# A change to a kernel

A Trainium2 kernel in Tile for eight cores. Each change is traced through the code before it is run; then its result is given, and at the end why.

## The inputs

From the reference program:

~~~python
kernel_name = 'mk_adj_preln_d2_adj_r2_8a7747'
~~~

The reference program's inputs, by name, type and shape, before any split over the cores:

~~~text
x: bfloat16 [1354, 128]
adj: bfloat16 [1354, 1354]
L0_gnn_weight: bfloat16 [128, 128]
L0_gnn_bias: bfloat16 [128]
L1_gnn_Wq: bfloat16 [1024, 128]
L1_gnn_Wk: bfloat16 [1024, 128]
L1_gnn_Wv: bfloat16 [1024, 128]
L1_gnn_Wo: bfloat16 [128, 1024]
~~~

## The kernel

This version passes the check below.

~~~python
import math
import concourse.bass as bass
from concourse import mybir, bass_isa
from concourse.masks import make_identity
BF = mybir.dt.bfloat16
F32 = mybir.dt.float32
AF = mybir.ActivationFunctionType
OP = mybir.AluOpType
AX = mybir.AxisListType
ET = mybir.EngineType
N = 1354
D = 128
H = 8
NT = 11
TAIL = N - 128 * (NT - 1)
HPC = 16
GPC = HPC * N
R = 170
GP = R * 128
QC = 452
AC = 339
ATMAX = 0.5 * math.log(1.996 / 0.004)
SCALE = D ** -0.5
QKMAX = 20.0
QKLIM = (QKMAX / SCALE) ** 2
SUMLO, SUMHI = math.exp(-5.0), math.exp(30.0)
def input_shard_spec():
    return {}
def tsz(t):
    return 128 if t < NT - 1 else TAIL
def kernel(tc, ins, outs):
    nc = tc.nc
    x, adj = ins["x"], ins["adj"]
    W, bias = ins["L0_gnn_weight"], ins["L0_gnn_bias"]
    Wo = ins["L1_gnn_Wo"]
    out = outs[0]
    V_, S_, P_, T_ = nc.vector, nc.scalar, nc.gpsimd, nc.tensor
    pid = nc.sync.partition_id()
    r0 = nc.sync.snap(pid * 169 + (pid // 4), min_val=0, max_val=1184)
    off = nc.sync.snap((pid % 4) * 32, min_val=0, max_val=96)
    off_p = (nc.gpsimd.partition_id() % 4) * 32
    off_a = (nc.scalar.partition_id() % 4) * 32
    import contextlib
    with contextlib.ExitStack() as es:
        cs = es.enter_context(tc.sbuf_pool(name="cs", bufs=1))
        ps = es.enter_context(tc.psum_pool(name="ps", bufs=2))
        dr = es.enter_context(tc.tile_pool(name="dr", bufs=1, space=bass.MemoryType.DRAM))
        es2 = contextlib.ExitStack()
        pr = es2.enter_context(tc.sbuf_pool(name="pr", bufs=1))
        def pS(dtype=F32):
            if dtype is F32:
                return ps.tile([128, 3, 512], F32, name="S", tag="S")
            return ps.tile([128, 3072], BF, name="Sb", tag="S")
        def pA(dtype=F32):
            if dtype is F32:
                return ps.tile([128, 512], F32, name="A", tag="A")
            return ps.tile([128, 1024], BF, name="Ab", tag="A")
        es.enter_context(tc.manual_schedule(engines={ET.PE, ET.Activation, ET.DVE, ET.Pool, ET.SP}))
        xo = cs.tile([128, 2, D], BF, name="xo")
        V_.memset(xo[:], 0.0)
        Ws = cs.tile([128, D], BF, name="Ws")
        nc.scalar.dma_start(out=Ws[:], in_=W[:, :])
        brow = cs.tile([128, D], BF, name="brow")
        nc.scalar.dma_start(out=brow[:], in_=bias[:].partition_broadcast(128))
        wraw = {}
        def load_w(nm, eng):
            w = pr.tile([128, H, D], BF, name="w" + nm)
            pat = "(h j) d -> j h d" if nm == "v" else "(j h) d -> j h d"
            eng.dma_start(out=w[:], in_=ins["L1_gnn_W" + nm][:, :].rearrange(pat, h=H))
            wraw[nm] = w
        load_w("k", nc.scalar)
        load_w("q", nc.scalar)
        S_.preload_act_table_set("natural_log_exp_and_others")
        nc.sync.dma_start(out=xo[:, 0, :], in_=x[bass.ds(r0, 128), :])
        nc.sync.dma_start(out=xo[0:42, 1, :], in_=x[bass.ds(r0 + 128, 42), :])
        ao = pr.tile([128, 2, N], BF, name="ao")
        nc.sync.dma_start(out=ao[:, 0, :], in_=adj[bass.ds(r0, 128), :])
        nc.sync.dma_start(out=ao[0:42, 1, :], in_=adj[bass.ds(r0 + 128, 42), :])
        ad = pr.tile([128, NT, N], BF, name="ad")
        for c0 in range(0, N, 384):
            c1 = min(c0 + 384, N)
            nc.sync.dma_start(out=ad[:, 0:10, c0:c1], in_=adj[0:1280, c0:c1].rearrange("(t p) m -> p t m", p=128))
            nc.sync.dma_start(out=ad[0:TAIL, 10, c0:c1], in_=adj[1280:N, c0:c1])
        ident = cs.tile([128, 128], BF, name="ident")
        make_identity(nc, ident[:])
        hp = cs.tile([128, 4], F32, name="hp")
        P_.memset(hp[:], 0.5)
        xt = cs.tile([128, 2, D + 2], BF, name="xt")
        P_.memset(xt[:], 0.0)
        sup = cs.tile([128, 2, D], F32, name="sup")
        P_.memset(sup[:], 0.0)
        lnb = cs.tile([128, 1], F32, name="lnb")
        P_.memset(lnb[:], -20.0 * math.log(2.0))
        eps = cs.tile([128, 1], F32, name="eps")
        P_.memset(eps[:], 1e-5)
        wo = cs.tile([128, 128, H], BF, name="wo")
        qT = cs.tile([128, HPC, QC], BF, name="qT")
        kT = cs.tile([128, HPC, N], BF, name="kT")
        E = cs.tile([128, NT, 3 * QC], BF, name="E")
        mcol = cs.tile([128, 1], F32, name="mcol")
        bnd = cs.tile([128, 8], F32, name="bnd")
        Vt = cs.tile([128, HPC, NT, 32], BF, name="Vt")
        P_.memset(E[:, :, N:], 1.0)
        P_.memset(qT[:, :, 450:452], 0.0)
        dq0 = {nm: dr.tile([H, 24 * 128], BF, name="d0" + nm) for nm in "qk"}
        dv0 = dr.tile([24 * 128, H], BF, name="dv0")
        dq = {nm: dr.tile([H, GP], BF, name="d" + nm) for nm in "qk"}
        dvn = dr.tile([GP, H], BF, name="dvn")
        dO = dr.tile([18, GP + 96], BF, name="dO")
        mrow = cs.tile([1, 4], F32, name="mrow")
        P_.memset(mrow[:], 0.0)
        P_.memset(mrow[:, 0:1], 1.0)
        P_.memset(mcol[:], 1.0)
        fill = cs.tile([18, 128], BF, name="fill")
        P_.memset(fill[:], 0.0)
        P_.memset(bnd[:], 0.0)
        dm = dr.tile([4, 1], F32, name="dm")
        nc.sync.dma_start(out=dm[:, :].rearrange("a b -> b a"), in_=mrow[:])
        nc.sync.dma_start(out=mcol[0:1, :], in_=dm[bass.ds(pid % 4, 1), :])
        nc.sync.dma_start(out=dO[:, 0:96], in_=fill[:, 0:96])
        nc.sync.dma_start(out=dO[:, 96 + GPC:GP + 96], in_=fill[:, 0:GP - GPC])
        def late_setup():
            P_.memset(Vt[:], 0.0)
            P_.memset(Vt[:, :, :, 8:9], 1.0)
        _c = [0]
        def col(n=2, dt=F32):
            _c[0] += 1
            return cs.tile([128, n], dt, name=f"c{_c[0]}")
        def div(o, a, b):
            q = col(a.shape[1])
            V_.reciprocal(q[:], b[:])
            V_.tensor_mul(o[:], a[:], q[:])
        blocks = ((0, 128), (128, R))
        junk = cs.tile([128, D], F32, name="junk")
        junk2 = cs.tile([128, D], F32, name="junk2")
        bn2, bnv, bt, b0, b1, bth, bf_, y2, y21, zc = [col(1) for _ in range(10)]
        V_.scalar_tensor_tensor(junk2[:], brow[:], 1.0, brow[:], OP.mult, OP.mult, accum_out=bn2[:])
        P_.tensor_tensor(bnv[:], bn2[:], hp[:, 0:1], OP.pow)
        P_.tensor_scalar_max(bnv[:], bnv[:], 1e-15)
        st = cs.tile([128, 2, 6], F32, name="st")
        mv = cs.tile([128, 2, 2], F32, name="mv")
        g = cs.tile([128, 2, D], BF, name="g")
        for b in range(2):
            V_.bn_stats(st[:, b, :], xo[:, b, :])
        for b in range(2):
            V_.bn_aggr(mv[:, b, :], st[:, b, :])
        for b in range(2):
            V_.tensor_scalar(g[:, b, :], xo[:, b, :], mv[:, b, 0:1], 0.0, OP.subtract, OP.max)
        ve, rve, sg, xn2, r, xn = [col() for _ in range(6)]
        V_.tensor_scalar_add(ve[:], mv[:, :, 1], 1e-5)
        V_.reciprocal(rve[:], ve[:])
        pW = pA(BF)
        T_.transpose(pW[:, 0:128], Ws[:], ident[:])
        WT = cs.tile([128, D], BF, name="WT")
        S_.activation(WT[:], pW[:, 0:128], AF.Copy)
        S_.activation(bt[:], bnv[:], AF.Exp, scale=-2.0)
        pg = pA(BF)
        for b in range(2):
            T_.transpose(pg[:, b * 128:b * 128 + 128], g[:, b, :], ident[:])
        gT = cs.tile([128, 256], BF, name="gT")
        V_.tensor_copy(gT[:], pg[:, 0:256])
        for b in range(2):
            S_.activation(junk[:], g[:, b, :], AF.Square, accum_out=sg[:, b:b + 1])
        Gp = pA()
        for b in range(2):
            T_.matmul(Gp[:, 160 * b:160 * b + 128], lhsT=gT[:, b * 128:b * 128 + 128], rhs=WT[:], start=True, stop=True)
        P_.tensor_tensor(r[:], rve[:], hp[:, 0:2], OP.pow)
        V_.tensor_mul(xn2[:], sg[:], rve[:])
        V_.tensor_scalar(b0[:], bt[:], -1.0, 1.0, OP.mult, OP.add)
        V_.tensor_scalar_add(b1[:], bt[:], 1.0)
        V_.tensor_scalar_max(xn2[:], xn2[:], 1e-30)
        P_.tensor_tensor(xn[:], xn2[:], hp[:, 0:2], OP.pow)
        gq = col()
        for b in range(2):
            S_.activation(junk[:], Gp[:, 160 * b:160 * b + 128], AF.Square, accum_out=gq[:, b:b + 1])
        div(bth, b0, b1)
        V_.tensor_scalar_min(bth[:], bth[:], 0.996)
        mxn2, mxn, imx, dh2, k0 = [col() for _ in range(5)]
        V_.tensor_mul(mxn2[:], gq[:], rve[:])
        V_.tensor_scalar_max(mxn2[:], mxn2[:], 1e-30)
        P_.tensor_tensor(mxn[:], mxn2[:], hp[:, 0:2], OP.pow)
        load_w("v", nc.gpsimd)
        div(bf_, bth, bnv)
        V_.tensor_mul(y2[:], bth[:], bth[:])
        hbr = cs.tile([128, D], F32, name="hbr")
        V_.tensor_scalar_mul(hbr[:], brow[:], bf_[:])
        V_.tensor_scalar_add(y21[:], y2[:], 1.0)
        aoT = pr.tile([128, 16, R], BF, name="aoT")
        ao_p = []
        def ao_flip(b):
            p = pS(BF)
            pv = p[:].rearrange("p (t c) -> p t c", c=256)
            kk = (128, 42)[b]
            for c in range(8):
                m0 = 169 * c + c // 4 + 128 * b
                T_.transpose(pv[0:kk, c, 0:128], ao[:, 0, m0:m0 + kk], ident[:])
                T_.transpose(pv[0:kk, c, 128:R], ao[0:42, 1, m0:m0 + kk], ident[0:42, 0:42])
            ao_p.append(pv)
        ao_flip(0)
        def artanh2(src, cap):
            nd, ln, o = col(4), col(4), col()
            V_.tensor_scalar(nd[:, 0:2], src, cap, 1.0, OP.min, OP.add)
            V_.tensor_scalar(nd[:, 2:4], src, cap, 1.0, OP.min, OP.subtract)
            V_.tensor_scalar_mul(nd[:, 2:4], nd[:, 2:4], -1.0)
            S_.activation(ln[:], nd[:], AF.Ln)
            V_.tensor_sub(o[:], ln[:, 0:2], ln[:, 2:4])
            return o
        at1 = artanh2(xn[:], 0.99999988)
        div(k0, at1, xn)
        s2, tt, t1, t0, al, k1 = [col() for _ in range(6)]
        V_.tensor_mul(s2[:], mxn[:], k0[:])
        S_.activation(tt[:], s2[:], AF.Exp, scale=-1.0)
        zb = cs.tile([128, 1], BF, name="zb")
        V_.scalar_tensor_tensor(junk2[:], WT[:], 1.0, hbr[:], OP.mult, OP.mult, accum_out=zc[:])
        V_.reciprocal(imx[:], mxn[:])
        V_.tensor_copy(zb[:], zc[:])
        for b in range(2):
            T_.matmul(Gp[:, 160 * b + 128:160 * b + 129], lhsT=gT[:, b * 128:b * 128 + 128], rhs=zb[:], start=True, stop=True,
                      skip_group_check=True)
        ao_flip(1)
        V_.tensor_scalar(t0[:], tt[:], -1.0, 1.0, OP.mult, OP.add)
        V_.tensor_scalar_add(t1[:], tt[:], 1.0)
        div(al, t0, t1)
        V_.tensor_scalar_min(al[:], al[:], 0.996)
        dsrc = Gp[:, 0:320].rearrange("p (b c) -> p b c", c=160)[:, :, 128]
        V_.scalar_tensor_tensor(dh2[:], dsrc, 2.0, r[:], OP.mult, OP.mult)
        V_.tensor_mul(k1[:], imx[:], dh2[:])
        xy2, x2, Ap, Q, q_, P1, u_, w_, den, rd, rd2, am = [col() for _ in range(12)]
        V_.tensor_mul(xy2[:], al[:], k1[:])
        V_.tensor_mul(x2[:], al[:], al[:])
        V_.tensor_mul(am[:], al[:], imx[:])
        V_.tensor_scalar_add(Ap[:], xy2[:], y21[:])
        V_.tensor_scalar(Q[:], x2[:], -1.0, 1.0, OP.mult, OP.add)
        V_.scalar_tensor_tensor(q_[:], x2[:], y2[:], xy2[:], OP.mult, OP.add)
        V_.tensor_mul(P1[:], Ap[:], al[:])
        V_.tensor_mul(u_[:], Ap[:], xy2[:])
        V_.tensor_scalar(den[:], q_[:], 1.0, 1e-15, OP.add, OP.max)
        V_.tensor_mul(P1[:], P1[:], P1[:])
        V_.scalar_tensor_tensor(w_[:], Q[:], y2[:], u_[:], OP.mult, OP.add)
        V_.reciprocal(rd[:], den[:])
        V_.tensor_mul(w_[:], w_[:], Q[:])
        V_.tensor_mul(rd2[:], rd[:], rd[:])
        h2, hn, ac, bc, ihn, ra = [col() for _ in range(6)]
        V_.tensor_add(h2[:], P1[:], w_[:])
        V_.tensor_mul(h2[:], h2[:], rd2[:])
        V_.tensor_scalar_max(h2[:], h2[:], 1e-30)
        def warm(n):
            p = pA()
            for _ in range(n):
                T_.matmul(p[:, 0:512], lhsT=ident[:], rhs=ao[:, 0, 0:512], start=True, stop=True)
        def e_step(t):
            m = tsz(t)
            p = pS(BF)
            for n in range(NT):
                k = tsz(n)
                T_.transpose(p[0:m, n * 128:n * 128 + k], ad[0:k, n, t * 128:t * 128 + m], ident[0:k, 0:k])
            S_.activation(E[0:m, t, 0:N], p[0:m, 0:N], AF.Exp, scale=2.0)
        S_.activation(aoT[:, 0:8, :], ao_p[0][:, 0:8, 0:R], AF.Copy)
        S_.activation(hn[:], h2[:], AF.Ln, scale=float(2.0 ** 40))
        S_.activation(hn[:], hn[:], AF.Exp, scale=0.5, bias=lnb[:])
        V_.tensor_mul(ac[:], Ap[:], am[:])
        V_.tensor_mul(rd2[:], r[:], rd[:])
        V_.tensor_mul(ac[:], ac[:], rd2[:])
        V_.tensor_mul(bc[:], Q[:], rd[:])
        V_.tensor_scalar_mul(ac[:], ac[:], 0.5)
        V_.tensor_scalar_mul(bc[:], bc[:], 0.5)
        at2_ = artanh2(hn[:], 0.996)
        e_step(0)
        V_.reciprocal(ihn[:], hn[:])
        V_.tensor_mul(ra[:], at2_[:], ihn[:])
        V_.tensor_mul(ac[:], ac[:], ra[:])
        V_.tensor_mul(xt[:, :, D], bc[:], ra[:])
        for b, (c0, c1) in enumerate(blocks):
            V_.tensor_scalar_mul(xt[0:c1 - c0, b, 0:D], Gp[0:c1 - c0, 160 * b:160 * b + 128], ac[0:c1 - c0, b:b + 1])
        xe = cs.tile([128, 8, 2 * (D + 2)], BF, name="xe")
        with tc.collective(replica_groups=[list(range(8))], shared_outs=[xe[:]], sems=1) as cc:
            (recv,) = cc.sems
            cc.remote_dma_broadcast_einops(xe[:], xt[:].rearrange("p b f -> p (b f)"), remote_sem=recv,
                                           repeat="R p f -> S p R f")
            nc.gpsimd.dma_start(out=wo[:], in_=Wo[:, :].rearrange("o (j h) -> o j h", h=H))
            cc.wait_inc(recv, 16, acquire=[xe[:]])
        wT = {}
        def flip(nm):
            w = pr.tile([128, H * 128], BF, name="wT" + nm)
            p = pA(BF)
            for h in range(H):
                T_.transpose(p[:, h * 128:h * 128 + 128], wraw[nm][:, h, :], ident[:])
            V_.tensor_copy(w[:], p[:])
            wT[nm] = w
        V_.tensor_copy(aoT[0:42, 8:16, :], ao_p[1][0:42, 0:8, 0:R])
        e_step(1)
        e_step(2)
        flip("k")
        flip("q")
        warm(4)
        sp = pA()
        xv = xe[:].rearrange("p c (b f) -> p c b f", b=2)
        for b, (c0, c1) in enumerate(blocks):
            i_ = 0
            for bb in range(2):
                for c in range(8):
                    kk = 128 if bb == 0 else (42 if c in (3, 7) else 41)
                    T_.matmul(sp[0:c1 - c0, 160 * b:160 * b + D + 1], lhsT=aoT[0:kk, 8 * bb + c, c0:c1],
                              rhs=xv[0:kk, c, bb, 0:D + 1], start=(i_ == 0), stop=(i_ == 15))
                    i_ += 1
        spc = col()
        for b, n_ in ((0, 128), (1, 42)):
            V_.tensor_copy(spc[0:n_, b:b + 1], sp[0:n_, 160 * b + D:160 * b + D + 1])
        for b, n_ in ((0, 128), (1, 42)):
            V_.scalar_tensor_tensor(sup[0:n_, b, :], hbr[0:n_, :], spc[0:n_, b:b + 1], sp[0:n_, 160 * b:160 * b + D],
                                    OP.mult, OP.add)
        s4, n4 = col(4), col(4)
        for b in range(2):
            S_.activation(junk[:], sup[:, b, :], AF.Square, accum_out=s4[:, b:b + 1])
        rsu = cs.tile([128, 2, D], F32, name="rsu")
        for b in range(2):
            V_.scalar_tensor_tensor(junk2[:], sup[:, b, :], 0.0, sup[:, b, :], OP.max, OP.mult, accum_out=s4[:, 2 + b:3 + b])
        V_.tensor_scalar_max(rsu[:], sup[:], 0.0)
        V_.tensor_scalar_max(s4[:], s4[:], 1e-30)
        P_.tensor_tensor(n4[:], s4[:], hp[:], OP.pow)
        late_setup()
        flip("v")
        e_step(3)
        warm(2)
        e_step(4)
        warm(2)
        f2, n2, c2, tq, u0, u1, i4 = [col() for _ in range(7)]
        V_.reciprocal(i4[:], n4[:, 0:2])
        V_.scalar_tensor_tensor(f2[:], n4[:, 0:2], ATMAX, i4[:], OP.min, OP.mult)
        V_.tensor_mul(n2[:], f2[:], n4[:, 2:4])
        V_.tensor_scalar_max(n2[:], n2[:], 1e-15)
        S_.activation(tq[:], n2[:], AF.Exp, scale=-2.0)
        e_step(5)
        warm(2)
        e_step(6)
        warm(2)
        V_.reciprocal(c2[:], n2[:])
        V_.tensor_mul(c2[:], c2[:], f2[:])
        V_.tensor_scalar(u0[:], tq[:], -1.0, 1.0, OP.mult, OP.add)
        V_.tensor_scalar_add(u1[:], tq[:], 1.0)
        div(u0, u0, u1)
        V_.scalar_tensor_tensor(c2[:], u0[:], 0.996, c2[:], OP.min, OP.mult)
        x1 = cs.tile([128, 2, D], F32, name="x1")
        for b in range(2):
            V_.scalar_tensor_tensor(x1[:, b, :], rsu[:, b, :], c2[:, b:b + 1], xo[:, b, :], OP.mult, OP.add)
        x1m = cs.tile([128, 2, D], F32, name="x1m")
        st2 = cs.tile([128, 2, 6], F32, name="st2")
        mv2 = cs.tile([128, 2, 2], F32, name="mv2")
        h1 = cs.tile([128, 2, D], BF, name="h1")
        rst = col(2)
        for b in range(2):
            V_.bn_stats(st2[:, b, :], x1[:, b, :])
        for b in range(2):
            V_.bn_aggr(mv2[:, b, :], st2[:, b, :])
        S_.activation(rst[:], mv2[:, :, 1], AF.Ln, bias=eps[:])
        S_.activation(rst[:], rst[:], AF.Exp, scale=-0.5)
        e_step(7)
        for b in range(2):
            V_.tensor_scalar(h1[:, b, :], x1[:, b, :], mv2[:, b, 0:1], rst[:, b:b + 1], OP.subtract, OP.mult)
        h1T = cs.tile([128, R], BF, name="h1T")
        warm(2)
        p = pA(BF)
        T_.transpose(p[:, 0:128], h1[:, 0, :], ident[:])
        T_.transpose(p[:, 128:R], h1[0:42, 1, :], ident[0:42, 0:42])
        V_.tensor_scalar_max(h1T[:], p[:, 0:R], 0.0)
        gsq = []
        def qkv(nm, b, split):
            c0, c1 = blocks[b]
            n_ = c1 - c0
            sb = pr.tile([128, H, 128], BF, name="qkvsb", bufs=6)
            dst = sb[0:n_, :, :].rearrange("p a b -> p (a b)")
            if split:
                pp = pS()
                ph = [pp[0:n_, 0, :], pp[0:n_, 1, :]]
            else:
                ph = [pA()[0:n_, :], pA()[0:n_, :]]
            for hf in range(2):
                T_.matmul(ph[hf], lhsT=h1T[:, c0:c1], rhs=wT[nm][:, hf * 512:hf * 512 + 512], start=True, stop=True)
            for hf in range(2):
                if split and hf == 0:
                    S_.activation(dst[:, 0:512], ph[0], AF.Copy)
                else:
                    V_.tensor_copy(dst[:, hf * 512:hf * 512 + 512], ph[hf])
            return nm, b, sb, n_, dst
        def put0(nm, sb, eng):
            if nm == "v":
                eng.dma_start(out=dv0[:, :].rearrange("(r j) h -> r (j h)", j=128), in_=sb[0:24].rearrange("r h j -> r (h j)"))
            else:
                eng.dma_start(out=dq0[nm][:, :].rearrange("h (r j) -> r h j", j=128), in_=sb[0:24])
        def put(nm, b, sb, n_, dst):
            c0, c1 = blocks[b]
            if nm == "v":
                nc.sync.dma_start(out=dvn[c0 * 128:c1 * 128, :].rearrange("(r j) h -> r (j h)", j=128), in_=dst)
                return
            nc.sync.dma_start(out=dq[nm][:, :].rearrange("h (r j) -> r h j", j=128)[c0:c1], in_=sb[0:n_])
            sqt = cs.tile([128, H, 128], BF, name="sqt", bufs=4)
            P_.tensor_mul(sqt[0:n_], sb[0:n_], sb[0:n_])
            gsq.append((n_, sqt))
        def load_heads(nm, d0, d1, eng):
            src = dq0 if d1 <= 2 else dq
            n_ = d1 - d0
            o_ = off if eng is nc.sync else off_a
            hv = src[nm][:, bass.ds(o_ + d0 * N, n_ * N)].rearrange("h (D n) -> h D n", n=N)
            for gi in range(3):
                if nm == "k":
                    eng.dma_start(out=kT[32 * gi:32 * gi + H, d0:d1, :], in_=hv)
                else:
                    w_ = QC if gi < 2 else 450
                    eng.dma_start(out=qT[32 * gi:32 * gi + H, d0:d1, 0:w_], in_=hv[:, :, gi * QC:gi * QC + w_])
        def load_v(hd, eng=nc.sync, o_=off):
            for t0_, n_ in ((0, 1280), (1280, TAIL)):
                src = (dv0 if hd < 2 else dvn)[bass.ds(o_ + (hd * N + t0_), n_), :]
                if t0_ == 0:
                    eng.dma_start(out=Vt[:, hd, 0:10, 0:H], in_=src.rearrange("(t m) h -> m t h", m=128))
                else:
                    eng.dma_start(out=Vt[0:TAIL, hd, 10, 0:H], in_=src)
        ka = qkv("k", 0, True)
        put0("k", ka[2], nc.sync)
        qa = qkv("q", 0, True)
        put0("q", qa[2], nc.scalar)
        va = qkv("v", 0, False)
        e_step(8)
        put0("v", va[2], nc.scalar)
        load_heads("k", 0, 2, nc.sync)
        load_heads("q", 0, 2, nc.sync)
        kb_ = qkv("k", 1, False)
        e_step(9)
        qb_ = qkv("q", 1, False)
        e_step(10)
        vb_ = qkv("v", 1, False)
        load_v(0)
        load_v(1)
        for it in (ka, kb_, qa, qb_, va, vb_):
            put(*it)
        load_heads("k", 2, 16, nc.sync)
        load_heads("q", 2, 16, nc.sync)
        P_.tensor_scalar_mul(x1m[:, 0, :], x1[:, 0, :], mcol[:])
        woT = cs.tile([128, H, D], BF, name="woT")
        def flip_wo():
            p = pA(BF)
            for h in range(H):
                T_.transpose(p[:, h * 128:h * 128 + 128], wo[:, :, h], ident[:])
            V_.tensor_copy(woT[:].rearrange("p a b -> p (a b)"), p[:])
        rsel = cs.tile([128, 1], F32, name="rsel")
        P_.memset(rsel[:], 0.0)
        for c in range(4):
            P_.affine_select(out=rsel[:], in_=rsel[:], pattern=[[0, 1]], compare_op=OP.not_equal, fill=1.0,
                             base=-(32 * c + 8), channel_multiplier=1)
        flag = cs.tile([1, 1], mybir.dt.int32, name="flag")
        def bound_qk(i):
            n_, sqt = gsq[i]
            p = pA()
            for h in range(H):
                T_.matmul(p[0:n_, 0:128], lhsT=ident[0:n_, 0:n_], rhs=sqt[0:n_, h, :], start=(h == 0), stop=(h == H - 1))
            V_.reduce_max(bnd[0:n_, i:i + 1], p[0:n_, 0:128], axis=AX.X)
        def bound_sum(ot):
            V_.reduce_max(bnd[:, 4:5], ot[:], axis=AX.X)
            V_.tensor_reduce(bnd[:, 5:6], ot[:], axis=AX.X, op=OP.min)
            V_.tensor_scalar(bnd[:, 4:5], bnd[:, 4:5], SUMHI, rsel[:], OP.is_gt, OP.mult)
            V_.tensor_scalar(bnd[:, 5:6], bnd[:, 5:6], SUMLO, rsel[:], OP.is_lt, OP.mult)
        def bound_flag():
            bal = cs.tile([128, 8], F32, name="bal")
            P_.partition_all_reduce(bal[:], bnd[:], channels=128, reduce_op=bass_isa.ReduceOp.max)
            yield
            b3 = cs.tile([1, 4], F32, name="b3")
            V_.tensor_tensor(b3[:, 0:1], bal[0:1, 0:1], bal[0:1, 2:3], OP.max)
            V_.tensor_tensor(b3[:, 1:2], bal[0:1, 1:2], bal[0:1, 3:4], OP.max)
            V_.tensor_mul(b3[:, 0:1], b3[:, 0:1], b3[:, 1:2])
            V_.tensor_single_scalar(b3[:, 0:1], b3[:, 0:1], QKLIM, OP.is_ge)
            V_.tensor_tensor(b3[:, 1:2], bal[0:1, 4:5], bal[0:1, 5:6], OP.max)
            V_.tensor_tensor(flag[:], b3[:, 0:1], b3[:, 1:2], OP.max)
            yield
        es2.close()
        wk = es.enter_context(tc.sbuf_pool(name="wk", bufs=3, reuse_waits="tile"))
        fl = {}
        dvh = dr.tile([H, N], BF, name="dvh")
        def slow_path():
            for hd in range(HPC):
                hb = hd * N
                nc.sync.dma_start(out=dvh[:, :].rearrange("h m -> m h"), in_=dvn[bass.ds(off + hb, N), :],
                                  allow_slow_non_contiguous=True)
                kh = [wk.tile([128, N], BF, name=f"fk{h}", bufs=1) for h in range(H)]
                share = ["oi0", "oi1", "oT0", "oT1", "ev0", "ev1", "fv6", "fv7"]
                vh = [wk.tile([128, N], BF, name=f"fv{h}", tag=share[h], bufs=1) for h in range(H)]
                for h in range(H):
                    nc.sync.dma_start(out=kh[h][:], in_=dq["k"][h, bass.ds(off + hb, N)].partition_broadcast(128))
                    nc.sync.dma_start(out=vh[h][:], in_=dvh[h, :].partition_broadcast(128))
                for n in range(NT):
                    k = tsz(n)
                    qb = wk.tile([128, H], BF, name="fqb", bufs=1)
                    nc.sync.dma_start(out=qb[0:k], in_=dq["q"][:, bass.ds(off + hb + n * 128, k)].rearrange("h n -> n h"),
                                      allow_slow_non_contiguous=True)
                    qf = wk.tile([128, H], F32, name="fqf", bufs=1)
                    V_.tensor_copy(qf[0:k], qb[0:k])
                    ar = wk.tile([128, N], BF, name="far", tag="pe", bufs=3)
                    nc.sync.dma_start(out=ar[0:k], in_=adj[n * 128:n * 128 + k, :])
                    sc = wk.tile([128, N], F32, name="fsc", bufs=1)
                    V_.tensor_scalar_mul(sc[0:k], ar[0:k], 2.0 / SCALE)
                    for h in range(H):
                        V_.scalar_tensor_tensor(sc[0:k], kh[h][0:k], qf[0:k, h:h + 1], sc[0:k], OP.mult, OP.add)
                    mx = wk.tile([128, 1], F32, name="fmx", bufs=1)
                    V_.reduce_max(mx[0:k], sc[0:k], axis=AX.X)
                    V_.tensor_scalar_mul(mx[0:k], mx[0:k], -SCALE)
                    pb = wk.tile([128, N], BF, name="fpb", tag="pe", bufs=3)
                    S_.activation(pb[0:k], sc[0:k], AF.Exp, scale=SCALE, bias=mx[0:k])
                    of = wk.tile([128, 9], F32, name="fof", bufs=1)
                    for h in range(H):
                        V_.scalar_tensor_tensor(sc[0:k], pb[0:k], 1.0, vh[h][0:k], OP.mult, OP.mult,
                                                accum_out=of[0:k, h:h + 1])
                    V_.reduce_sum(of[0:k, 8:9], pb[0:k], axis=AX.X)
                    ob = wk.tile([128, 9], BF, name="fob", bufs=1)
                    V_.tensor_copy(ob[0:k], of[0:k])
                    nc.sync.dma_start(out=dO[9:18, hb + 96 + n * 128:hb + 96 + n * 128 + k].rearrange("e n -> n e"), in_=ob[0:k],
                                      allow_slow_non_contiguous=True)
        def guard():
            f = nc.values_load(flag[:], engines=[ET.DVE, ET.Activation, ET.SP], min_val=0, max_val=1)
            with tc.If(f > 0, preferred_fallthrough_block=False):
                slow_path()
        every = {}
        badd = wk.tile([64, 8, D], BF, name="badd", bufs=1)
        P_.memset(badd[:], 0.0)
        base = [out[0:676, :].rearrange("(c r) d -> r c d", r=169),
                out[677:1353, :].rearrange("(c r) d -> r c d", r=169)]
        def project(b):
            n_ = 128 if b == 0 else 42
            fs = nc.sync.value_load(flag[:], min_val=0, max_val=1)
            dv = dO[bass.ds(fs * 9, 9), bass.ds(96 - off, GP)].rearrange("e (r j) -> r e j", j=128)
            oi = wk.tile([128, 9, 128], BF, name=f"oi{b}", bufs=1)
            if b == 0:
                nc.sync.dma_start(out=oi[:], in_=dv[0:128])
            else:
                nc.sync.dma_start(out=oi[0:42], in_=dv[128:170])
            yield
            p = pA(BF)
            T_.transpose(p[:, 0:n_], oi[0:n_, 8, :], ident[0:n_, 0:n_])
            rc = wk.tile([128, 128], F32, name=f"rc{b}", bufs=1)
            V_.tensor_scalar_max(rc[:, 0:n_], p[:, 0:n_], 1e-36)
            V_.reciprocal(rc[:, 0:n_], rc[:, 0:n_])
            yield
            p = pA(BF)
            for h in range(H):
                T_.transpose(p[:, h * 128:h * 128 + n_], oi[0:n_, h, :], ident[0:n_, 0:n_])
            oT = wk.tile([128, H, 128], BF, name=f"oT{b}", bufs=1)
            V_.tensor_mul(oT[:, :, 0:n_], p[:].rearrange("p (h r) -> p h r", h=H)[:, :, 0:n_],
                          rc[:, 0:n_].unsqueeze(1).to_broadcast([128, H, n_]))
            yield
            p = pA()
            for h in range(H):
                T_.matmul(p[0:n_, 0:D], lhsT=oT[:, h, 0:n_], rhs=woT[:, h, :], start=(h == 0), stop=(h == H - 1))
            ys = wk.tile([128, D], BF, name=f"ys{b}", bufs=1)
            if b == 1:
                P_.memset(ys[:], 0.0)
            V_.tensor_add(ys[0:n_], p[0:n_, 0:D], x1m[:, 0, :] if b == 0 else x1[0:n_, 1, :])
            ev = wk.tile([128, 8, D], BF, name=f"ev{b}", bufs=1)
            with tc.collective(replica_groups=[list(range(8))], shared_outs=[ev[:]], sems=1) as cc:
                (recv,) = cc.sems
                cc.remote_dma_broadcast_einops(ev[:], ys[:], remote_sem=recv, repeat="R p f -> S p R f")
                cc.wait_inc(recv, 16, acquire=[ev[:]])
            every[b] = ev
            if b == 0:
                for hf in range(2):
                    nc.sync.dma_start(out=base[hf][1:128], in_=ev[1:128, 4 * hf:4 * hf + 4, :])
                    nc.sync.dma_start(out=base[hf][0:1, 0:1], in_=ev[0:1, 4 * hf:4 * hf + 1, :])
                    nc.gpsimd.dma_start(out=badd[41:42, 4 * hf:4 * hf + 3, :], in_=ev[0:1, 4 * hf + 1:4 * hf + 4, :])
            else:
                o1 = wk.tile([42, 8, D], BF, name="o1", bufs=1)
                V_.tensor_add(o1[:], ev[0:42], badd[0:42])
                for hf, eng in ((0, nc.sync), (1, nc.scalar)):
                    b0 = 1 + 677 * hf
                    eng.dma_start(out=out[b0:b0 + 676, :].rearrange("(c r) d -> r c d", r=169)[127:169],
                                  in_=o1[:, 4 * hf:4 * hf + 4, :])
            yield
        units = [(hd, t) for hd in range(HPC) for t in range(NT)]
        ptile, acc = {}, {}
        def av(i):
            hd, t = units[i]
            m = tsz(t)
            if t == 0:
                acc[hd] = pA()
            a = acc[hd]
            pt = ptile.pop(i)
            for c in range(4):
                T_.matmul(a[32 * c:32 * c + 32, 0:AC], lhsT=Vt[0:m, hd, t, :], rhs=pt[0:m, AC * c:AC * c + AC],
                          start=(t == 0), stop=(t == NT - 1), skip_group_check=True, tile_position=(0, 32 * c))
            if t == NT - 1:
                ot = wk.tile([128, AC], BF, name="ot", bufs=3)
                V_.tensor_copy(ot[:], a[:, 0:AC])
                if hd == 0:
                    bound_sum(ot)
                for c in range(4):
                    ln = AC if c < 3 else N - 3 * AC
                    i0 = 96 + N * hd + AC * c
                    (nc.sync, nc.scalar if hd == HPC - 1 else nc.sync)[c % 2].dma_start(out=dO[0:9, i0:i0 + ln], in_=ot[32 * c:32 * c + 9, 0:ln])
                acc.pop(hd)
        if True:
            LAG = 2
            g0 = project(0)
            step = lambda: next(g0)
            nop = lambda: None
            bf = bound_flag()
            pj = [step, nop, nop, step, step, nop, step]
            for i, (hd, t) in enumerate(units):
                m = tsz(t)
                s = pS()
                for gi in range(3):
                    T_.matmul(s[0:m, gi, 0:QC], lhsT=kT[32 * gi:32 * gi + H, hd, t * 128:t * 128 + m],
                              rhs=qT[32 * gi:32 * gi + H, hd, :], start=True, stop=True, tile_position=(32 * gi, 0))
                pe = wk.tile([128, 3 * QC], BF, name="pe", bufs=3)
                S_.activation(pe[0:m].rearrange("p (a b) -> p a b", b=QC), s[0:m, :, 0:QC], AF.Exp, scale=SCALE)
                pt = wk.tile([128, 3 * QC], BF, name="pt", bufs=4)
                V_.tensor_mul(pt[0:m], pe[0:m], E[0:m, t, :])
                ptile[i] = pt
                if t == 0 and hd + 2 < HPC:
                    load_v(hd + 2)
                if t == 6 and 2 <= hd < 6:
                    bound_qk(hd - 2)
                if t == 6 and hd in (6, 7):
                    next(bf)
                if t == 6 and hd == 8:
                    guard()
                if t == 6 and hd == 9:
                    flip_wo()
                if i >= LAG:
                    av(i - LAG)
                if i >= 13 * NT + 4 and pj:
                    pj.pop(0)()
            for i in range(len(units) - LAG, len(units)):
                av(i)
        for _ in project(1):
            pass
~~~

## The check

Each version is built for the chip and then run in the instruction-level simulator with its race detector on. The run must end, and the outputs must be finite and agree with the reference within bounds. A version can fail by a data race, a semaphore race, a deadlock, NaN or inf, wrong values, a read of memory that it has not written, or a refusal by the build. The simulator fills memory that was never written with NaN and refuses most reads of bytes that still belong to an earlier tile. Tile gives a tile its slot at its first write; tiles of one tag take their slots in the order in which the code first writes them, while other ready work may be reordered; a deadlock over slots is found when the kernel is built.

## Change 1, to the kernel above

~~~diff
--- before.py
+++ after.py
@@ -436,11 +436,11 @@
         load_heads("q", 2, 16, nc.sync)
         P_.tensor_scalar_mul(x1m[:, 0, :], x1[:, 0, :], mcol[:])
         woT = cs.tile([128, H, D], BF, name="woT")
-        def flip_wo():
+        def flip_wo(h0):
             p = pA(BF)
-            for h in range(H):
-                T_.transpose(p[:, h * 128:h * 128 + 128], wo[:, :, h], ident[:])
-            V_.tensor_copy(woT[:].rearrange("p a b -> p (a b)"), p[:])
+            for h in range(h0, h0 + 4):
+                T_.transpose(p[:, (h - h0) * 128:(h - h0) * 128 + 128], wo[:, :, h], ident[:])
+            V_.tensor_copy(woT[:, h0:h0 + 4, :].rearrange("p a b -> p (a b)"), p[:, 0:512])
         rsel = cs.tile([128, 1], F32, name="rsel")
         P_.memset(rsel[:], 0.0)
         for c in range(4):
@@ -452,6 +452,8 @@
             p = pA()
             for h in range(H):
                 T_.matmul(p[0:n_, 0:128], lhsT=ident[0:n_, 0:n_], rhs=sqt[0:n_, h, :], start=(h == 0), stop=(h == H - 1))
+                if h == 3:
+                    yield
             V_.reduce_max(bnd[0:n_, i:i + 1], p[0:n_, 0:128], axis=AX.X)
         def bound_sum(ot):
             V_.reduce_max(bnd[:, 4:5], ot[:], axis=AX.X)
@@ -537,16 +539,19 @@
             V_.tensor_scalar_max(rc[:, 0:n_], p[:, 0:n_], 1e-36)
             V_.reciprocal(rc[:, 0:n_], rc[:, 0:n_])
             yield
-            p = pA(BF)
-            for h in range(H):
-                T_.transpose(p[:, h * 128:h * 128 + n_], oi[0:n_, h, :], ident[0:n_, 0:n_])
             oT = wk.tile([128, H, 128], BF, name=f"oT{b}", bufs=1)
-            V_.tensor_mul(oT[:, :, 0:n_], p[:].rearrange("p (h r) -> p h r", h=H)[:, :, 0:n_],
-                          rc[:, 0:n_].unsqueeze(1).to_broadcast([128, H, n_]))
-            yield
+            for h0 in (0, 4):
+                p = pA(BF)
+                for h in range(h0, h0 + 4):
+                    T_.transpose(p[:, (h - h0) * 128:(h - h0) * 128 + n_], oi[0:n_, h, :], ident[0:n_, 0:n_])
+                V_.tensor_mul(oT[:, h0:h0 + 4, 0:n_], p[:, 0:512].rearrange("p (h r) -> p h r", h=4)[:, :, 0:n_],
+                              rc[:, 0:n_].unsqueeze(1).to_broadcast([128, 4, n_]))
+                yield
             p = pA()
             for h in range(H):
                 T_.matmul(p[0:n_, 0:D], lhsT=oT[:, h, 0:n_], rhs=woT[:, h, :], start=(h == 0), stop=(h == H - 1))
+                if h == 3:
+                    yield
             ys = wk.tile([128, D], BF, name=f"ys{b}", bufs=1)
             if b == 1:
                 P_.memset(ys[:], 0.0)
@@ -593,12 +598,19 @@
                     (nc.sync, nc.scalar if hd == HPC - 1 else nc.sync)[c % 2].dma_start(out=dO[0:9, i0:i0 + ln], in_=ot[32 * c:32 * c + 9, 0:ln])
                 acc.pop(hd)
         if True:
-            LAG = 2
+            LAG = 3
             g0 = project(0)
-            step = lambda: next(g0)
-            nop = lambda: None
             bf = bound_flag()
-            pj = [step, nop, nop, step, step, nop, step]
+            todo = {}
+            for k_ in range(4):
+                gq_ = bound_qk(k_)
+                todo[2 + k_, 4] = todo[2 + k_, 6] = lambda gq_=gq_: next(gq_, 0)
+            todo[6, 6] = todo[7, 6] = lambda: next(bf)
+            todo[8, 6] = guard
+            todo[9, 4] = lambda: flip_wo(0)
+            todo[9, 6] = lambda: flip_wo(4)
+            for key in ((13, 2), (13, 5), (13, 7), (13, 9), (14, 2), (14, 4)):
+                todo[key] = lambda: next(g0)
             for i, (hd, t) in enumerate(units):
                 m = tsz(t)
                 s = pS()
@@ -607,23 +619,15 @@
                               rhs=qT[32 * gi:32 * gi + H, hd, :], start=True, stop=True, tile_position=(32 * gi, 0))
                 pe = wk.tile([128, 3 * QC], BF, name="pe", bufs=3)
                 S_.activation(pe[0:m].rearrange("p (a b) -> p a b", b=QC), s[0:m, :, 0:QC], AF.Exp, scale=SCALE)
-                pt = wk.tile([128, 3 * QC], BF, name="pt", bufs=4)
+                pt = wk.tile([128, 3 * QC], BF, name="pt", bufs=5)
                 V_.tensor_mul(pt[0:m], pe[0:m], E[0:m, t, :])
                 ptile[i] = pt
                 if t == 0 and hd + 2 < HPC:
                     load_v(hd + 2)
-                if t == 6 and 2 <= hd < 6:
-                    bound_qk(hd - 2)
-                if t == 6 and hd in (6, 7):
-                    next(bf)
-                if t == 6 and hd == 8:
-                    guard()
-                if t == 6 and hd == 9:
-                    flip_wo()
+                if (hd, t) in todo:
+                    todo[hd, t]()
                 if i >= LAG:
                     av(i - LAG)
-                if i >= 13 * NT + 4 and pj:
-                    pj.pop(0)()
             for i in range(len(units) - LAG, len(units)):
                 av(i)
         for _ in project(1):
~~~

### Trace

1. The hunks, in order.
- `flip_wo(h0)`: four transposes per call into half of an "A" PSUM tile, copied to `woT[:, h0:h0+4, :]`.
- `bound_qk` becomes a generator with a `yield` after h == 3. Its eight matmuls into one "A" bank are split over two calls.
- `project`: the eight transposes become two groups of four, each in its own "A" tile with its own `tensor_mul` into `oT`. The projection matmul gains a `yield` after h == 3.
- `LAG` goes from 2 to 3. The `pj` list becomes a `todo` table keyed by (hd, t).
- `pt` goes from 4 to 5 buffers.
- The loop calls `todo[hd, t]()` before `av(i - LAG)`. The old `pj.pop(0)()` came after `av`.

2. `flip_wo`. For h0 = 4 the columns are (h - 4) * 128, so 0..511, and the copy takes `p[:, 0:512]` into a slice of 4 * 128 = 512 elements per partition. Both calls together write h = 0..7, at (9,4) and (9,6). The first reader is the projection matmul at (14,2), so `woT` is complete there.

3. PSUM slots. "S" holds two tiles of three banks and "A" two of one bank, which is all eight. `acc[hd]` is first written at i = 11*hd + 3, trip (hd, 3), and its last copy is issued at (hd+1, 2). Does a tile held across a yield starve the next one?
- `bound_qk(0)` takes the other slot at (2,4) and is read by `reduce_max` at (2,6). `acc[3]` comes only at (3,3). No third tile is wanted in between.
- The projection tile of `project(0)` is taken at (14,2), before `av(151)` = (13,10) finishes `acc[13]`. At (14,3) `acc[14]` needs the slot of `acc[13]`, whose copy is already issued. The projection tile finishes at (14,4).
- The transpose tiles at (13,5), (13,7) and (13,9) each end within their call, beside `acc[13]`.
There is no cycle over slots.

4. Accumulation across a yield. Can another matmul with the start flag clear the bits of the half-finished group? The PSUM page of the Trainium skill puts the clearing at the written bank and its quadrants. The matmuls between (2,4) and (2,6) go to "S" banks and to `acc[2]` in the other "A" bank, so the open sum keeps its bits. The same holds for (14,2) to (14,4).

5. Generator counts. `bound_qk` has one yield: the first `next` reaches it and the second runs `reduce_max` and returns the default 0 given in `next(gq_, 0)`. `gq_=gq_` binds each generator. `bf` is advanced at (6,6) and (7,6), and it has two yields. The last `bnd` column comes at (5,6), before the all-reduce; `bound_sum` runs at i = 13. `guard` at (8,6) follows the flag written at (7,6). `project(0)` yields after the load, after `rc`, twice in the transposes, after h == 3 and at the end. That is six, matching the six keys.

6. `pt` with a lag of 3. At trip i, tile i is written before `av(i-3)` reads tile i-3, so four are live, and five buffers leave one spare. The growth is 3*452*2 = 2712 bytes per partition; the total of `wk` is not formed here, and `pr` is closed before it. `ptile.pop(i)` still finds its entry.

7. The earlier start of `project(0)`. The old first step ran at i = 13*11 + 4 = 147, after `av(145)`, so head 12's final unit 142 was stored at i = 144. The new first step is keyed (13, 2), i = 143 + 2 = 145. At that trip `if (hd, t) in todo: todo[hd, t]()` comes first and `av(i - LAG)` = `av(142)` comes next. Unit 142 is 12*11 + 10, so (12, 10): the unit at which `t == NT - 1` creates `ot` and issues the four stores of head 12 into `dO`. The load is therefore written in the code before those stores.

8. Does the load touch head 12? `dv = dO[bass.ds(fs * 9, 9), bass.ds(96 - off, GP)]`, and `oi` takes `dv[0:128]`, which is 128*128 = 16384 columns from 96 - off. In head coordinates this covers -off to 16384 - off. Head 12 starts at 12*1354 = 16248. With off = 0 the load takes 136 columns of it; with 32, 104; with 64, 72; with 96, 40. On every core it reads some, all in the first store chunk, columns 0..338 of the head.

9. Who else writes those bytes? The fills are `dO[:, 0:96]` and `dO[:, 96 + GPC:GP + 96]`, with GPC = 21664, so columns 96 + 16248 onward are not filled. `slow_path` writes only rows 9:18 and only when the flag is set. With the flag at 0, rows 0:9 are read, and their only writer is the store after the load. Could dependency tracking move the store ahead? It is a later write after an earlier read in traced order, so the store waits for the load, not the reverse. `tc.manual_schedule` names all the engines used, and nothing printed reorders the two. It is therefore not a race: the stale order is enforced.

10. What follows. The load brings unwritten DRAM bytes, filled with NaN in the simulator, into `oi` partitions 126 and 127 at off = 0 (16248 = 126*128 + 120). At (13,5) the row of sums, `oi[0:n_, 8, :]`, is transposed and goes to `reciprocal`; at (13,7) the heads follow. If the read itself were let through, NaN would travel on to `ys` and to the output.

11. Remaining places. `project(1)` runs after all `av` calls, so its load follows every store. `load_v(hd + 2)` writes a separate head slice of `Vt`, so the longer lag adds no overlap.

12. Weighing. Slots, accumulation groups, generator counts and the halved transposes all close. The certain fault on every core is the `dO` load at (13,2), one call ahead of the stores of head 12. The forecast is a read of DRAM never written, first met at that load, with NaN as its consequence if the read is not itself refused.

Verdict before the run: it reads memory that it has not written, or goes out of bounds (chance of passing: 3 in 100).

### Result

The version produced NaN or inf.

~~~text
concourse.bass_interp.WorkerFailure: Worker process crashed during simulation: 1 (exit code 1), 2 (exit code 1), 3 (exit code 1), 4 (exit code 1), 5 (exit code 1), 6 (exit code 1), 7 (exit code 1), 8 (exit code 1)
Worker 1 raised bass_rust.NonfiniteError: dO_168 has 1224 nan elements, 0.830078125%
(The other workers' errors are in this exception's `raised`, and on stderr.)
~~~

## Trying a fix

Steps 7 and 8 found it: 1224 NaN elements are nine rows of 136 columns, the off = 0 share of head 12, and 0.830078125% of 9 * 16384. The first `next(g0)` has to follow `av(142)`; key (13, 3) supplies that. `project(1)` already follows every store.

~~~diff
--- before.py
+++ after.py
@@ -610,5 +610,5 @@
             todo[9, 4] = lambda: flip_wo(0)
             todo[9, 6] = lambda: flip_wo(4)
-            for key in ((13, 2), (13, 5), (13, 7), (13, 9), (14, 2), (14, 4)):
+            for key in ((13, 3), (13, 5), (13, 7), (13, 9), (14, 2), (14, 4)):
                 todo[key] = lambda: next(g0)
             for i, (hd, t) in enumerate(units):
~~~

At trip 146 the four stores of head 12 are already issued, so the load waits for them and ends inside head 12 on every core. Six keys still match six yields, and the load still precedes (13, 5). Slots and buffers are unchanged. The remaining risk is a second fault later on, in the sum held open from (14, 2) to (14, 4) or its collective; the slot count there closes, so it weighs little. Chance of passing: 95 in 100.

The patched version passed the check.

The run confirms that the first key alone clears this fault; the patched version was not run on a chip. The patch cures it: the load is now a read traced after the stores, so it must wait for them. It gives up one trip of the head start, leaving two trips instead of three before (13, 5). The other five keys, the split groups and the lag stand, and no other place needs mending.

## Why change 1 failed

The deciding rule is the settled one that Tile orders conflicting accesses as the code writes them: a read traced ahead of a store is not held for it. The kernel before the change was protected because its first step ran at i = 147, and with a lag of 2 the stores of head 12 had already been issued at i = 144.

On a chip the harm is real by the code: whatever the DRAM held would go through `oi` and `ys` to `out` in place of part of head 12 (not run).

The trace in hindsight. Steps 7 and 8 decided it.

Step 3 is false in "before `av(151)` = (13,10)": unit (13, 10) is 13 * 11 + 10 = 153, so the call at (14, 2), i = 156, is `av(153)`. The slot argument stands. Step 9 is false in "columns 96 + 16248 onward are not filled": the second fill covers 21760 to 21855. The columns that the load wrongly read stay unfilled.

The first result settles step 12's doubt: the error is NaN found in `dO`, not a refusal to read unwritten bytes. Step 9's order holds: the store is a later write of bytes that the load reads, so it waits, and no race was reported. The patched version passed, so no second fault lay behind the first.

To carry over. When a software pipeline's lag or a deferred step's trip moves, recompute the trip, and the place within it, where the last store that the step reads is issued, using the load's full column range and every core's offset.
